# A change to a kernel

A Trainium2 kernel in Tile. Each change is traced through the code before it is run; then its result is given, and at the end why.

## The inputs

From the reference program:

~~~python
kernel_name = 'mk_xattn_seq_d2_seqx_r4_f62b4f'
~~~

The reference program's inputs, by name, type and shape:

~~~text
x: float32 [8, 256, 512]
ctx_2048: float32 [8, 256, 512]
mask_1x1xSxS2_fc1: float32 [1, 1, 256, 256]
mask_Bx1xSxS2_ff1: float32 [8, 1, 256, 256]
L0_xattn_ln1_s: float32 [512]
L0_xattn_ln1_b: float32 [512]
L0_xattn_w_qkv: float32 [512, 1536]
L0_xattn_b_qkv: float32 [1536]
L0_xattn_w_ao: float32 [512, 512]
L0_xattn_b_ao: float32 [512]
L0_xattn_ln2_s: float32 [512]
L0_xattn_ln2_b: float32 [512]
L0_xattn_w_q: float32 [512, 512]
L0_xattn_b_q: float32 [512]
L0_xattn_w_kv: float32 [512, 1024]
L0_xattn_b_kv: float32 [1024]
L0_xattn_w_co: float32 [512, 512]
L0_xattn_b_co: float32 [512]
L0_xattn_ln3_s: float32 [512]
L0_xattn_ln3_b: float32 [512]
L0_xattn_w1: float32 [512, 2048]
L0_xattn_b1: float32 [2048]
L0_xattn_w2: float32 [2048, 512]
L0_xattn_b2: float32 [512]
L1_xattn_ln1_w: float32 [512]
L1_xattn_ln1_b: float32 [512]
L1_xattn_ln2_w: float32 [512]
L1_xattn_ln2_b: float32 [512]
L1_xattn_maa_x: float32 [512]
L1_xattn_maa_w1: float32 [512, 160]
L1_xattn_maa_w2: float32 [5, 32, 512]
L1_xattn_maa_stack: float32 [1, 5, 512]
L1_xattn_time_decay: float32 [512]
L1_xattn_td_w1: float32 [512, 64]
L1_xattn_td_w2: float32 [64, 512]
L1_xattn_u: float32 [32, 16, 1]
L1_xattn_Wr: float32 [512, 512]
L1_xattn_Wk: float32 [512, 512]
L1_xattn_Wv: float32 [512, 512]
L1_xattn_Wg: float32 [512, 512]
L1_xattn_Wo: float32 [512, 512]
L1_xattn_gn_w: float32 [512]
L1_xattn_gn_b: float32 [512]
L1_xattn_ffn_maa_k: float32 [512]
L1_xattn_ffn_maa_r: float32 [512]
L1_xattn_Wfk: float32 [512, 512]
L1_xattn_Wfr: float32 [512, 512]
L1_xattn_Wfv: float32 [512, 512]
~~~

## The kernel

This version passes the check below. Parts that the changes do not touch are left out, as marked.

~~~python
from contextlib import ExitStack, nullcontext
import concourse.bass as bass
import concourse.tile as tile
from concourse import mybir
from concourse._compat import with_exitstack
F32 = mybir.dt.float32
F32R = mybir.dt.float32r
AF = mybir.ActivationFunctionType
ALU = mybir.AluOpType
AX = mybir.AxisListType
PSUM = bass.MemoryType.PSUM
DRAM = bass.MemoryType.DRAM
I32 = mybir.dt.int32
P = 128
D = 512
KC = 4
T = 256
EPS = 1e-5
CV = {}
_at = 0
for _n, _w in (
    ("ln1s", 4), ("ln1b", 4), ("bqkv", 12), ("ln2s", 4), ("ln2b", 4), ("bq", 4), ("bkv", 8),
    ("ln3s", 4), ("ln3b", 4), ("b1", 16), ("n1w", 4), ("n1b", 4), ("n2w", 4), ("n2b", 4),
    ("maax", 4), ("stack", 20), ("fmk", 4), ("fmr", 4), ("gnw", 4), ("gnb", 4),
):
    CV[_n] = (_at, _w)
    _at += _w
NCV = _at
RV = {n: i for i, n in enumerate(("bao", "bco", "b2", "td"))}
def slots(text):
    r = {}
    for item in text.split():
        name, at = item.split(":")
        r[name] = []
        for part in at.split(","):
            lo, _, hi = part.partition("-")
            r[name] += [f"{lo[0]}{i}" for i in range(int(lo[1:]), int((hi or lo)[1:]) + 1)]
    return r
SLOTS = {
    "attn": slots(
        "x:a0,a1 xr:a2 y:a3 u:a4-a7 s:a8-a11 v:a12,a13 ch:a14 cl:a15 stk:a16-a21 "
        "w:a16-a23 w1:d1,d3 e:b0-b3 pt:a22-a25 rb:b9 mc:d0,d1 mn:d2,d3 row:b8 sums:c0 mx:c1 rs_:c2 rsp:c3 cp:c4,c6"
    ),
    "mlp": slots("w:a8-a11 x:a0,a1 xr:a2 y:a3 u:a4-a7 hf:a12,a13 hid:a16-a23 row:b8"),
    "time": slots(
        "w:a24,a25 x:a0 xs:a4-a7 y:a3 s:a8-a11 m2h:d0 m2g:a14,a15 n:b0,b1 d2:b9 m1:d1 xn:d2 xa:d3,a13 xb:d5 "
        "in:a16-a19 ob:a12 vm:a20,a21 r0t:a22 sts:a23 on_:a2 "
        "ks:b2,b3 X:a24,a25 A:a1 sq:b8 cm:c2 gr:c3 dts:c6 s0t:c7"
    ),
    "chan": slots(
        "w:a6,a7 yn:a0,d1 g:d3 x4:a14 x5:a15 s:a8-a11,a3,a13 xs:a4,a5 kk:a6,a7 rr:b0,b1 kf:d0,d2"
    ),
}
SEQ = (
    "a0 b0 a1 e0 c0 b1 a2 e1 c1 d0 b2 a3 e2 c2 d1 b3 a4 e3 c3 d2 b4 a5 e4 c4 d3 b5 a6 e5 c5 d4 b6 a7 e6 c6 b7 "
    "e7 p0 o0 p1 t0 o1 d5 c7 p2 k0 r0 t1 v0 o2 p3 k1 r1 d6 t2 v1 o3 p4 k2 r2 t3 v2 o4 p5 k3 r3 d7 "
    "t4 v3 o5 p6 k4 r4 t5 v4 o6 p7 k5 r5 t6 v5 o7 k6 r6 t7 v6 k7 r7 v7"
)
BANKS = {
    "attn": slots("mm:k0,k1 sc:k2,k3 tr:k4,k5 cx:k6,k7"),
    "mlp": slots("tp:k4,k5 o:k0-k3 out:k6,k7"),
    "time": slots("tp:k2,k3 o:k0,k1 lo:k4 wtp:k5 up:k6,k7"),
    "chan": slots("tp:k2,k4 o:k5 o2:k1,k3,k0"),
}
AT = {
    "a": -0.5, "b": -8.75, "e": 1.8, "c": -9.5, "d": -9.3,
    "t": 6.5, "v": 7.65, "o": 5.8, "p": 4.9, "k": 7.05, "r": 7.2,
}
PACE = 1000
def r32(ap):
    return ap.bitcast(F32)
@with_exitstack
def block_kernel(ctx: ExitStack, tc: tile.TileContext, a: dict, out: bass.AP):
    nc = tc.nc
    NB = out.shape[0]
    V, S, G, TE = nc.vector, nc.scalar, nc.gpsimd, nc.tensor
    const = ctx.enter_context(tc.tile_pool(name="const", bufs=1))
    dram = ctx.enter_context(tc.tile_pool(name="dram", bufs=1, space=DRAM))
    wpool = ctx.enter_context(tc.tile_pool(name="w", bufs=4))
    wst = ctx.enter_context(tc.tile_pool(name="wst", bufs=2))
    wk = ctx.enter_context(tc.tile_pool(name="wk", bufs=1))
    psp = ctx.enter_context(tc.tile_pool(name="ps", bufs=1, space=PSUM))
    w = wst.tile([P, D], F32, name="w")
    nc.sync.dma_start(out=w[:, 0:P], in_=a["ident"])
    identr = const.tile([P, P], F32R, name="ident")
    V.tensor_copy(identr, w[:, 0:P])
    ident = r32(identr)
    cv = const.tile([P, NCV], F32, name="cv")
    nc.sync.dma_start(out=cv, in_=a["cvec"])
    pm = const.tile([P, 4], F32, name="pm")
    nc.sync.dma_start(out=pm, in_=a["pmask"])
    hl = const.tile([P, 2], F32, name="hl")
    nc.sync.dma_start(out=hl, in_=a["hilo"])
    pick = const.tile([8, P], F32R, name="pick")
    w = wst.tile([P, D], F32, name="w")
    nc.sync.dma_start(out=w[0:8, 0:P], in_=a["pick"])
    V.tensor_copy(pick, w[0:8, 0:P])
    nhalf = const.tile([P, 2], F32, name="nhalf")
    G.memset(nhalf, -0.5)
    def c(name, i):
        at, _ = CV[name]
        return cv[:, at + i : at + i + 1]
    phase, turn = [""], {}
    def wt(name, shape, dt=F32):
        tag = name
        if name in SLOTS[phase[0]]:
            tags = SLOTS[phase[0]][name]
            i = turn.get((phase[0], name), 0)
            turn[phase[0], name] = i + 1
            tag = tags[i % len(tags)]
        return wk.tile(shape, dt, name=name, tag=tag)
    def bank(kind, shape):
        kind = {"attn": {"tp": "mm", "o": "mm", "out": "mm"}, "time": {"mp": "tp"}}.get(phase[0], {}).get(kind, kind)
        tags = BANKS[phase[0]][kind]
        i = turn.get((phase[0], kind, "bank"), 0)
        turn[phase[0], kind, "bank"] = i + 1
        return psp.tile(shape, F32, name=kind, tag=tags[i % len(tags)])
    def load_row(name, tag="row"):
        t = wt(tag, [P, D])
        nc.sync.dma_start(out=t, in_=a["rvec"][RV[name] : RV[name] + 1, :].broadcast_to([P, D]))
        return t
    def centred(w, n, m=None):
        m = wt("cm", [P, n]) if m is None else m
        w3 = w.rearrange("p (h j) -> p h j", j=16)
        V.tensor_reduce(m, w3, AX.X, ALU.add)
        V.scalar_tensor_tensor(w3, m.unsqueeze(2).broadcast_to([P, n, 16]), -1.0 / 16.0, w3, ALU.mult, ALU.add)
    def load_unit(src, tag="w", centre=False, heads=False):
        hi, lo = wpool.tile([P, KC, D], F32R, name="whi"), wpool.tile([P, KC, D], F32R, name="wlo")
        n = 2 if SLOTS[phase[0]][tag][0][0] == "a" else 1
        for k in range(0, KC, n):
            w = wt(tag, [P, n, D])
            if heads:
                for i in range(4):
                    nc.sync.dma_start(out=w[32 * i : 32 * i + 32, 0, :], in_=src[P * i + 32 * k : P * i + 32 * k + 32, :])
            else:
                nc.sync.dma_start(out=w, in_=src[k * P : (k + n) * P, :].rearrange("(k p) d -> p k d", p=P))
            if centre:
                centred(w.rearrange("p k d -> p (k d)"), n * 32)
            S.copy(hi[:, k : k + n, :], w)
            V.tensor_tensor(lo[:, k : k + n, :], w, r32(hi[:, k : k + n, :]), ALU.subtract)
        return hi, lo
    def by_heads(name, i):
        t = wt("cp", [P, KC])
        for hm in range(4):
            for hc in range(4):
                nc.sync.dma_start(out=t[32 * hc : 32 * hc + 32, hm : hm + 1], in_=c(name, i + hc)[32 * hm : 32 * hm + 32, :])
        return t
    latest = [None]
    def mm3(o, ah, al, bh, bl, first, last):
        TE.matmul(o, ah, bh, start=first, stop=False)
        TE.matmul(o, ah, bl, start=False, stop=False)
        latest[0] = TE.matmul(o, al, bh, start=False, stop=last)
    def layernorm(x, xn=None, act=False):
        st = wt("st", [P, 2, 6])
        mv = wt("mv", [P, 2, 2])
        for t in range(2):
            V.bn_stats(st[:, t, :], x[:, t, :])
            V.bn_aggr(mv[:, t, :], st[:, t, :])
        rstd = wt("rstd", [P, 2])
        G.tensor_scalar(rstd, mv[:, :, 1], EPS, None, ALU.add)
        G.tensor_tensor(rstd, rstd, nhalf, ALU.pow)
        xn = x if xn is None else xn
        if act:
            nm = wt("nm", [P, 2])
            S.activation(nm, mv[:, :, 0], AF.Copy, scale=-1.0)
            for t in range(2):
                S.activation(nm[:, t : t + 1], nm[:, t : t + 1], AF.Copy, scale=rstd[:, t : t + 1])
                S.activation(xn[:, t, :], x[:, t, :], AF.Identity, bias=nm[:, t : t + 1], scale=rstd[:, t : t + 1])
            return xn
        for t in range(2):
            V.tensor_scalar(xn[:, t, :], x[:, t, :], mv[:, t, 0:1], rstd[:, t : t + 1], ALU.subtract, ALU.mult)
        return xn
    def to_t(xn, emit, kind="tp", behind=nullcontext):
        for k2 in range(2):
            tp = bank(kind, [P, 2, T])
            for kk in range(2):
                for t in range(2):
                    with behind():
                        latest[0] = TE.transpose(tp[:, kk, t * P : (t + 1) * P], xn[t][:, (2 * k2 + kk) * P : (2 * k2 + kk + 1) * P], ident)
            emit(k2, tp)
    def both(x):
        return [x[:, t, :] for t in range(2)]
    def split(y, eng=None, tag="s"):
        hi = wt(tag, [P, KC, T], F32R)
        lo = wt(tag, [P, KC, T], F32R)
        S.copy(hi, y)
        (eng or V).tensor_tensor(lo, y, r32(hi), ALU.subtract)
        return hi, lo
    def split_t(x, tag="s"):
        hi = wt(tag, [P, KC, T], F32R)
        lo = wt(tag, [P, KC, T], F32R)
        def emit(k2, tp):
            sl = slice(2 * k2, 2 * k2 + 2)
            S.copy(hi[:, sl, :], tp)
            V.tensor_tensor(lo[:, sl, :], tp, r32(hi[:, sl, :]), ALU.subtract)
        to_t(both(x), emit)
        return hi, lo
    def affine_t(xn, y, sname, bname):
        def emit(k2, tp):
            for kk in range(2):
                k = 2 * k2 + kk
                S.activation(y[:, k, :], tp[:, kk, :], AF.Identity, bias=c(bname, k), scale=c(sname, k))
        to_t(both(xn), emit)
        return y
    def ln_t(x, sname, bname):
        return split(affine_t(layernorm(x), wt("y", [P, KC, T]), sname, bname), G, "u")
    def proj_t(w, xt, emit, kind="o", noc=4, pairs=False):
        (wh, wl), (xh, xl) = w, xt
        for o2 in range(noc // 2):
            o = bank(kind, [P, 2, T])
            for oo in range(2):
                oc = 2 * o2 + oo
                cs = slice(oc * P, (oc + 1) * P)
                for k in range(KC):
                    mm3(o[:, oo, :], wh[:, k, cs], wl[:, k, cs], xh[:, k, :], xl[:, k, :], k == 0, k == KC - 1)
                if not pairs:
                    emit(oc, o[:, oo, :])
            if pairs:
                emit(slice(2 * o2, 2 * o2 + 2), o)
    def proj_n(ws, xts, emit, kind="o"):
        for t in range(2):
            ts = slice(t * P, (t + 1) * P)
            o = bank(kind, [P, D])
            n = len(ws)
            for u in range(n):
                (wh, wl), (xh, xl) = ws[u], xts[u]
                for k in range(KC):
                    mm3(o, xh[:, k, ts], xl[:, k, ts], wh[:, k, :], wl[:, k, :], u == 0 and k == 0, u == n - 1 and k == KC - 1)
            emit(t, o)
    def tok(ap):
        return ap.rearrange("(t p) d -> p t d", p=P)
    def load_x(src, tag):
        x = wt(tag, [P, 2, D])
        nc.sync.dma_start(out=x, in_=tok(src))
        return x
    def add_row(x, r):
        for t in range(2):
            G.tensor_tensor(x[:, t, :], x[:, t, :], r, ALU.add)
    def residual_out(ws, xts, base, dst):
        proj_n(ws, xts, lambda t, o: V.tensor_tensor(base[:, t, :], o, base[:, t, :], ALU.add), "out")
        nc.sync.dma_start(out=tok(dst), in_=base)
    def dtile(name, shape):
        return dram.tile(shape, F32, name=name)
    def mask_terms(src):
        m = wst.tile([P, D], F32, name="w").rearrange("p (t k) -> p t k", t=2)
        nc.sync.dma_start(out=m, in_=src.rearrange("(t p) k -> p t k", p=P))
        mc = wt("mc", [P, 2, T])
        mn = wt("mn", [P, 2, T])
        G.tensor_scalar(mc, m, -1.0 / (32.0 ** 0.5), None, ALU.mult)
        G.tensor_scalar(mn, m, 1.0, -10000.0, ALU.subtract, ALU.mult)
        return mc, mn
    def qk_t(w, xt, bname, b0):
        hi = wt("s", [P, KC, T], F32R)
        lo = wt("s", [P, KC, T], F32R)
        def emit(oc, o):
            S.activation(hi[:, oc, :], o, AF.Identity, bias=c(bname, b0 + oc))
            V.scalar_tensor_tensor(lo[:, oc, :], o, c(bname, b0 + oc), r32(hi[:, oc, :]), ALU.add, ALU.subtract)
        proj_t(w, xt, emit)
        return hi, lo
    def v_n(w, xt):
        v = wt("v", [P, 2, D])
        proj_n([w], [xt], lambda t, o: S.copy(v[:, t, :], o))
        return v
    def stack(q, k):
        qs, ks = [], []
        for hm in range(4):
            for t, parts, got in ((q, (0, 0, 1, 1), qs), (k, (0, 1, 0, 1), ks)):
                d = wt("stk", [P, KC, T], F32R)
                for i, part in enumerate(parts):
                    nc.sync.dma_start(out=r32(d)[32 * i : 32 * i + 32], in_=r32(t[part])[32 * hm : 32 * hm + 32])
                got.append(d)
        return qs, ks
    def attend(qs, ks, v, mc, mn, cp):
        hi = wt("ch", [P, KC, T], F32R)
        lo = wt("cl", [P, KC, T], F32R)
        for h2 in range(2):
            cx = bank("cx", [P, 2, T])
# ... lines 278 to 302 left out
                def product(kk, hc):
                    h = 4 * hc + hm
                    return TE.matmul(cx[32 * hc : 32 * hc + 32, kk2, :], v[:, kk, 32 * h : 32 * h + 32], pts[hc][:, kk, :], start=kk == 0, stop=kk == 1)
# ... lines 306 to 335 left out
    x2 = [dtile(f"x2_{b}", [T, D]) for b in range(NB)]
    x2p = [dtile(f"x2p_{b}", [T, D]) for b in range(NB)]
    x3 = [dtile(f"x3_{b}", [T, D]) for b in range(NB)]
    x5 = [dtile(f"x5_{b}", [T, D]) for b in range(NB)]
    gt = [dtile(f"gt_{b}", [P, KC, T]) for b in range(NB)]
    yg = [dtile(f"yg_{b}", [T, D]) for b in range(NB)]
    W = {}
    class SelfAttention:
        slots = "attn"
        def a(self, b, _):
            x = load_x(a["x"][b], "x")
            if b == 0:
                for i, n in enumerate(("q", "k", "v")):
                    W[0, n] = load_unit(a["wqkv"][:, i * D : (i + 1) * D])
                W["mask"] = mask_terms(a["smask"][0, 0])
            return ln_t(x, "ln1s", "ln1b")
        def b(self, b, xt):
            q = qk_t(W[0, "q"], xt, "bqkv", 0)
            k = qk_t(W[0, "k"], xt, "bqkv", 4)
            s = stack(q, k)
            return s, v_n(W[0, "v"], xt)
        def c(self, b, got):
            if b == 0:
                W[0, "o"] = load_unit(a["wao"], "w1", heads=True)
                W[0, "cp"] = by_heads("bqkv", 8)
            s, v = got
            return attend(*s, v, *W["mask"], W[0, "cp"])
        def d(self, b, cx):
            if b == 0:
                W[0, "row"] = load_row("bao")
            x = load_x(a["x"][b], "xr")
            add_row(x, W[0, "row"])
            residual_out([W[0, "o"]], [cx], x, x1[b])
    class CrossAttention:
        slots = "attn"
        def a(self, b, _):
            if b == 0:
                W[1, "k"] = load_unit(a["wkv"][:, 0:D], "w1")
                W[1, "v"] = load_unit(a["wkv"][:, D : 2 * D], "w1")
                W[1, "q"] = load_unit(a["wq"], "w1")
            et = split_t(load_x(a["ctx"][b], "x"), "u")
            return et, ln_t(load_x(x1[b], "x"), "ln2s", "ln2b")
        def b(self, b, got):
            et, xt = got
            mask = mask_terms(a["cmask"][b, 0])
            k = qk_t(W[1, "k"], et, "bkv", 0)
            v = v_n(W[1, "v"], et)
            q = qk_t(W[1, "q"], xt, "bq", 0)
            return mask, stack(q, k), v
        def c(self, b, got):
            if b == 0:
                W[1, "o"] = load_unit(a["wco"], "w1", heads=True)
                W[1, "cp"] = by_heads("bkv", 4)
            mask, s, v = got
            return attend(*s, v, *mask, W[1, "cp"])
        def d(self, b, cx):
            if b == 0:
                W[1, "row"] = load_row("bco")
            x = load_x(x1[b], "xr")
            add_row(x, W[1, "row"])
            residual_out([W[1, "o"]], [cx], x, x2[b])
    class Mlp:
        slots = "mlp"
        def __init__(self, half):
            self.half = half
        def a(self, b, _):
            h0 = self.half * 1024
            if b == 0:
                self.w1 = [load_unit(a["w1"][:, h0 + u * D : h0 + (u + 1) * D]) for u in range(2)]
            return ln_t(load_x(x2[b], "x"), "ln3s", "ln3b")
        def b(self, b, xt):
            return xt
        def c(self, b, xt):
            h0 = self.half * 1024
            if b == 0:
                self.w2 = [load_unit(a["w2"][h0 + u * D : h0 + (u + 1) * D, :]) for u in range(2)]
            hs = []
            for u in range(2):
                hf = wt("hf", [P, KC, T])
                hh = wt("hid", [P, KC, T], F32R)
                hl = wt("hid", [P, KC, T], F32R)
                def emit(oc, o):
                    S.activation(hf[:, oc, :], o, AF.Gelu_apprx_tanh, bias=c("b1", self.half * 8 + u * 4 + oc))
                    V.tensor_copy(hh[:, oc, :], hf[:, oc, :])
                    V.tensor_tensor(hl[:, oc, :], hf[:, oc, :], r32(hh[:, oc, :]), ALU.subtract)
                proj_t(self.w1[u], xt, emit)
                hs.append((hh, hl))
            return hs
        def d(self, b, hs):
            x = load_x((x2p if self.half else x2)[b], "xr")
            if self.half == 0:
                if b == 0:
                    self.row = load_row("b2")
                add_row(x, self.row)
            residual_out(self.w2, hs, x, x2p[b] if self.half == 0 else x3[b])
    last = [None]
    def behind():
        return nullcontext() if last[0] is None else tc.issue_after(last[0].ins)
    def shifted(xc, st, b, sx):
        G.tensor_tensor(sx[:, :, 1:], xc[:, :, : T - 1], xc[:, :, 1:], ALU.subtract)
        G.tensor_tensor(sx[:, :, 0:1], st[:, :, b : b + 1], xc[:, :, 0:1], ALU.subtract)
        return sx
    def heads(ap):
        return ap.rearrange("p t (h j) -> p (t h) j", j=16)
    def to_dram(src, dst, t):
        nc.sync.dma_start(out=dst[:, t * P : (t + 1) * P, :].rearrange("e p d -> p e d"), in_=src.rearrange("p (e d) -> p e d", e=8))
    def staged(shape):
        return wst.tile(shape, F32, name="w")
    class TimeMix:
        slots = "time"
        def a(self, b, _):
            if b == 0:
                for n in "gkvr":
                    W[n] = load_unit(a["w" + n], centre=n == "v")
                W["st1"] = wt("st1", [P, KC, NB])
                nc.sync.dma_start(out=W["st1"], in_=a["st1"])
                self.weights()
                ones5 = wt("n", [P, 5, 32])
                G.memset(ones5, 0.0)
                G.memset(ones5[:, :, 0:2], 1.0)
                self.xn = wt("xn", [P, 5, 4, 32], F32R)
                S.copy(self.xn[:, :, 3, :], ones5)
            xc = affine_t(layernorm(load_x(x3[b], "x"), act=True), wt("xs", [P, KC, T]), "n1w", "n1b")
            sx = shifted(xc, W["st1"], b, wt("xs", [P, KC, T]))
            xn = self.xn
            xs_ = [wt("xa", [P, 4, T], F32R), wt("xb", [P, 1, T], F32R)]
            for t in range(2):
                ts = slice(t * P, (t + 1) * P)
                lo_ps = bank("lo", [P, 160])
                for k in range(KC):
                    TE.matmul(lo_ps, xc[:, k, ts], W["m1"][:, k, :], start=k == 0, stop=False)
                for k in range(KC):
                    TE.matmul(lo_ps, sx[:, k, ts], W["m1x"][:, k, :], start=False, stop=k == KC - 1)
                tf = lo_ps.rearrange("p (f j) -> p f j", f=5)
                S.activation(tf, tf, AF.Tanh)
                S.copy(xn[:, :, 0, :], tf)
                S.copy(xn[:, :, 1, :], tf)
                V.tensor_tensor(xn[:, :, 2, :], tf, r32(xn[:, :, 0, :]), ALU.subtract)
                for i, (f0, n) in enumerate(((0, 4), (4, 1))):
                    tp = bank("lo", [P, n, P])
                    for ff in range(n):
                        TE.transpose(tp[:, ff, :].bitcast(F32R), xn[:, f0 + ff].rearrange("p r j -> p (r j)"), identr)
                    S.copy(xs_[i][:, :, ts], tp)
            return xc, sx, xs_
        def weights(self):
            md = wt("m1", [P, KC, 384])
            W["m1"], W["m1x"], W["d1"] = md[:, :, 0:160], md[:, :, 160:320], md[:, :, 320:384]
            nc.sync.dma_start(out=W["m1"], in_=a["maa1"].rearrange("(k p) n -> p k n", p=P))
            nc.sync.dma_start(out=W["d1"], in_=a["td1"].rearrange("(k p) n -> p k n", p=P))
            for k in range(KC):
                V.tensor_scalar(W["m1x"][:, k, :], W["m1"][:, k, :], c("maax", k), None, ALU.mult)
            W["m2"] = []
            for g in range(3):
                w2 = wt(("m2h", "m2g", "m2g")[g], [P, (1, 2, 2)[g], D], F32R)
                for i in range((1, 2, 2)[g]):
                    f = (0, 1, 3)[g] + i
                    W["m2"].append(w2[:, i, :])
                    w = wst.tile([P, D], F32, name="w")
                    G.memset(w, 0.0)
                    for r in range(3):
                        nc.sync.dma_start(out=w[32 * r : 32 * r + 32, :], in_=a["maa2"][32 * f : 32 * f + 32, :])
                    for r in range(2):
                        nc.sync.dma_start(out=w[96 + r : 97 + r, :], in_=a["stackr"][f : f + 1, :])
                    S.copy(w2[:, i, :], w)
                    wl = wst.tile([P, D], F32, name="w")
                    V.tensor_tensor(wl, w, r32(w2[:, i, :]), ALU.subtract)
                    V.tensor_scalar(w2[:, i, :], r32(w2[:, i, :]), hl[:, 0:1], None, ALU.mult)
                    V.scalar_tensor_tensor(w2[:, i, :], wl, hl[:, 1:2], r32(w2[:, i, :]), ALU.mult, ALU.add)
            W["d2"] = wt("d2", [P, D])
            nc.sync.dma_start(out=W["d2"][0:64, :], in_=a["td2"])
            nc.sync.dma_start(out=W["d2"][64:65, :], in_=a["rvec"][RV["td"] : RV["td"] + 1, :])
            W["ubc"] = wt("ubc", [P, 64])
            nc.sync.dma_start(out=W["ubc"], in_=a["ubc"])
        def mixed(self, got, f, emit):
            xc, sx, xs_ = got
            for k2 in range(2):
                mp = bank("mp", [P, 2, T])
                for kk in range(2):
                    cs = slice((2 * k2 + kk) * P, (2 * k2 + kk + 1) * P)
                    TE.matmul(mp[:, kk, :], W["m2"][f][:, cs], xs_[f // 4][:, f % 4, :], start=True, stop=True)
                ks = slice(2 * k2, 2 * k2 + 2)
                V.tensor_tensor(mp, mp, sx[:, ks, :], ALU.mult)
                emit(ks, mp, xc[:, ks, :])
        def mixed_split(self, got, f):
            hi = wt("s", [P, KC, T], F32R)
            lo = wt("s", [P, KC, T], F32R)
            def emit(ks, mp, xc):
                V.tensor_tensor(mp, mp, xc, ALU.add)
                S.copy(hi[:, ks, :], mp)
                V.tensor_tensor(lo[:, ks, :], mp, r32(hi[:, ks, :]), ALU.subtract)
            self.mixed(got, f, emit)
            return hi, lo
        def project(self, got, f, name, b):
            dst = dtile(f"{name}_{b}", [8, T, 64])
            def emit(t, o):
                n = wt("n", [P, D])
                S.copy(n, o)
                to_dram(n, dst, t)
            proj_n([W[name]], [self.mixed_split(got, f)], emit)
            return dst
        def b(self, b, got):
            def emit_g(ks, o):
                th = wt("n", [P, 2, T])
                S.activation(th, o, AF.Tanh, scale=0.5)
                V.scalar_tensor_tensor(th, th, 1.0, o, ALU.add, ALU.mult)
                nc.sync.dma_start(out=gt[b][:, ks, :], in_=th)
            proj_t(W["g"], self.mixed_split(got, 4), emit_g, pairs=True)
            return got, self.project(got, 0, "k", b)
        def e(self, b, got):
# ... lines 545 to 565 left out
            return rd, kd, vd, wd
        def n_tile(self, src, t, name=None):
            n_ = wt(name, [P, D]) if name else staged([P, D])
            nc.sync.dma_start(out=n_.rearrange("p (e d) -> p e d", e=8), in_=src[:, t * P : (t + 1) * P, :].rearrange("e p d -> p e d"))
            return n_
        def c(self, b, got):
            rd, kd, vd, wd = got
            def from_dram(src):
                d_ = wt("in", [P, 16, 64])
                nc.sync.dma_start(out=d_, in_=src.rearrange("e (c t) d -> (e c) t d", t=16))
                return d_
# ... lines 577 to 582 left out
            A = wt("A", [P, 16, 16, 4])
            def part(t, s_, dims):
                return bass.AP(A.tensor, A.offset + 64 * t + 4 * s_, [A.ap[0], *dims])
            X = wt("X", [P, 1024])
# ... lines 587 to 590 left out
            for m in (1, 2, 4, 8):
                nb = 8 // m
                R, K, Wd = (z.rearrange("p (n u) d -> p n u d", n=nb) for z in (rb, kb, wb))
                if m < 4:
                    for i in range(m):
                        X = wt("X", [P, 1024])[:, 0:512]
# ... lines 597 to 603 left out
                else:
                    ni = 16 // m
                    for n in range(nb):
                        for i in range(0, m, ni):
                            t0, s0 = (2 * n + 1) * m + i, 2 * n * m
                            X = wt("X", [P, 1024])
# ... lines 610 to 622 left out
            for t in range(16):
                n = t + 1
                Y = wt("X", [P, 1024])[:, : 64 * n] if t else ob[:, 0, :]
# ... lines 626 to 631 left out
                if t:
                    V.tensor_reduce(ob[:, t, :], Y.rearrange("p (d s) -> p d s", s=n), AX.X, ALU.add)
            def back(src, name):
                dst = dtile(f"{name}_{b}", [8, T, 64])
                nc.sync.dma_start(out=dst.rearrange("e (c t) d -> (e c) t d", t=16), in_=src)
                return dst
# ... lines 638 to 640 left out
        def d(self, b, got):
# ... lines 642 to 654 left out
            ks = [self.n_tile(ksd, t, "ks") for t in range(2)]
# ... lines 656 to 690 left out
            for q in range(4):
# ... lines 692 to 701 left out
                for par in range(2):
                    V.scalar_tensor_tensor(ov, op.rearrange("p t g j c -> p (t g) j c")[:, :, :, par], pm[:, 2 + par : 3 + par], ov, ALU.mult, ALU.add)
            oh = heads(o)
            gn = bank("up", [P, 3, 64])
            for t in range(2):
                sq = wt("sq", [P, D])
                S.activation(sq, o[:, t, :], AF.Square)
                V.tensor_reduce(gn[:, 0, 32 * t : 32 * t + 32], sq.rearrange("p (h j) -> p h j", j=16), AX.X, ALU.add)
            r = rsqrt(gn)
            V.tensor_tensor(oh, oh, r.unsqueeze(2).broadcast_to([P, 64, 16]), ALU.mult)
            nc.sync.dma_start(out=tok(yg[b]), in_=o)
    def rsqrt(gn):
        h, v, y = (gn[:, i, :] for i in range(3))
        r = wt("gr", [P, 64])
        V.tensor_scalar(v, h, 1.0 / 16.0, EPS, ALU.mult, ALU.add)
        V.tensor_scalar(h, v, -0.5, None, ALU.mult)
        V.tensor_scalar(y.bitcast(I32), v.bitcast(I32), 1, None, ALU.logical_shift_right)
        V.tensor_scalar(r.bitcast(I32), y.bitcast(I32), -1.0, 1597463007.0, ALU.mult, ALU.add)
        for i in range(3):
            V.tensor_tensor(y, h, r, ALU.mult)
            V.tensor_tensor(y, y, r, ALU.mult)
            V.scalar_tensor_tensor(v if i == 2 else r, y, 1.5, r, ALU.add, ALU.mult)
        return v
    def in_turn(unit):
        with behind():
            unit()
        last[0] = latest[0]
    def scaled(tp, k2, nm):
        for kk in range(2):
            k = 2 * k2 + kk
            S.activation(tp[:, kk, :], tp[:, kk, :], AF.Identity, bias=c(nm + "b", k), scale=c(nm + "w", k))
        return slice(2 * k2, 2 * k2 + 2)
    def parts():
        return wt("s", [P, KC, T], F32R), wt("s", [P, KC, T], F32R)
    def split_ps(hl_, ks, ps):
        S.copy(hl_[0][:, ks, :], ps)
        V.tensor_tensor(hl_[1][:, ks, :], ps, r32(hl_[0][:, ks, :]), ALU.subtract)
    class ChannelMix:
        slots = "chan"
        def __init__(self):
            self.yt, self.xr, self.xk, self.rr, self.kk = ({} for _ in range(5))
        def p(self, b):
            if b == 0:
                for n in ("o", "fk", "fr", "fv"):
                    W[n] = load_unit(a["w" + n])
                W["st0"] = wt("st0", [P, KC, NB])
                nc.sync.dma_start(out=W["st0"], in_=a["st0"])
            yn = wt("yn", [P, 2, D])
            nc.sync.dma_start(out=yn, in_=tok(yg[b]))
            g = wt("g", [P, KC, T])
            nc.sync.dma_start(out=g, in_=gt[b])
            self.yt[b] = yt = parts()
            def gated(k2, tp):
                ks = scaled(tp, k2, "gn")
                V.scalar_tensor_tensor(tp, tp, 0.5, g[:, ks, :], ALU.mult, ALU.mult)
                split_ps(yt, ks, tp)
            to_t(both(yn), gated)
        def o(self, b):
            x4 = load_x(x3[b], "x4")
            in_turn(lambda: proj_n([W["o"]], [self.yt.pop(b)], lambda t, o: V.tensor_tensor(x4[:, t, :], o, x4[:, t, :], ALU.add), "o2"))
            self.yn = layernorm(x4, wt("yn", [P, 2, D]), act=True)
            nc.sync.dma_start(out=tok(x5[b]), in_=x4)
        def t(self, b):
            self.xr[b], self.xk[b] = xr, xk = parts(), parts()
            def mixes(k2, tp):
                ks = scaled(tp, k2, "n2")
                both_ = wt("xs", [P, 2, 2, T])
                xc, sx = both_[:, 0], both_[:, 1]
                S.copy(xc, tp)
                V.tensor_tensor(sx[:, :, 1:], tp[:, :, : T - 1], xc[:, :, 1:], ALU.subtract)
                V.tensor_tensor(sx[:, :, 0:1], W["st0"][:, ks, b : b + 1], tp[:, :, 0:1], ALU.subtract)
                for nm, y, hl_ in (("fmr", bank("o", [P, 2, T]), xr), ("fmk", tp, xk)):
                    for kk in range(2):
                        V.scalar_tensor_tensor(y[:, kk, :], sx[:, kk, :], c(nm, 2 * k2 + kk), tp[:, kk, :], ALU.mult, ALU.add)
                    split_ps(hl_, ks, y)
            in_turn(lambda: to_t(both(self.yn), mixes))
        def r(self, b):
            self.rr[b] = rr = [wt("rr", [P, D]) for t in range(2)]
            in_turn(lambda: proj_n([W["fr"]], [self.xr.pop(b)], lambda t, o: S.activation(rr[t], o, AF.Tanh, scale=0.5), "o2"))
        def k(self, b):
            kh = wt("kk", [P, KC, T], F32R)
            kl = wt("kk", [P, KC, T], F32R)
            self.kk[b] = kh, kl
            def emit3(ks, o):
                kf = wt("kf", [P, 2, T])
                S.activation(kf, o, AF.Relu)
                V.scalar_tensor_tensor(o, o, 0.0, kf, ALU.max, ALU.mult)
                S.copy(kh[:, ks, :], o)
                V.tensor_tensor(kl[:, ks, :], o, r32(kh[:, ks, :]), ALU.subtract)
            in_turn(lambda: proj_t(W["fk"], self.xk.pop(b), emit3, "o2", pairs=True))
        def v(self, b):
            rr, x4 = self.rr.pop(b), load_x(x5[b], "x5")
            def emit4(t, o):
                V.scalar_tensor_tensor(o, rr[t], 1.0, o, ALU.add, ALU.mult)
                V.scalar_tensor_tensor(x4[:, t, :], o, 0.5, x4[:, t, :], ALU.mult, ALU.add)
            in_turn(lambda: proj_n([W["fv"]], [self.kk.pop(b)], emit4, "o2"))
            nc.sync.dma_start(out=tok(out[b]), in_=x4)
    jobs = [(ph, b) for ph in (SelfAttention(), CrossAttention(), Mlp(0), Mlp(1)) for b in range(NB)]
    tm, cm = TimeMix(), ChannelMix()
    got = {}
    def run(ph, stage, b, key):
        phase[0] = ph.slots
        got[key] = getattr(ph, stage)(b, got.get(key))
    seq = SEQ.split()
    def mix(n):
        for _ in range(min(n, len(seq))):
            stage, b = seq[0][0], int(seq.pop(0)[1:])
            if not base:
                base.append(tc.cur_priority)
            with tc.high_priority(tc.cur_priority - base[0] - int(PACE * (b + AT[stage]))):
                if stage in "potrkv":
                    phase[0] = cm.slots
                    getattr(cm, stage)(b)
                else:
                    run(tm, stage, b, ("t", b))
    base = []
    for i in range(-2, len(jobs) + 1):
        for stage, j in (("c", i), ("d", i - 1), ("b", i + 1), ("a", i + 2)):
            if 0 <= j < len(jobs):
                ph, b = jobs[j]
                run(ph, stage, b, j)
        if i >= len(jobs) - 2:
            mix(1 + (i == len(jobs) - 1))
    mix(len(seq))
def _arrays(inp):
    import numpy as np
# ... lines 828 to 831 left out
    cvec = np.concatenate(
        [cols(v) for v in (
            l0("ln1_s"), l0("ln1_b"), l0("b_qkv"), l0("ln2_s"), l0("ln2_b"), l0("b_q"), l0("b_kv"),
            l0("ln3_s"), l0("ln3_b"), l0("b1"), l1("ln1_w"), l1("ln1_b"), l1("ln2_w"), l1("ln2_b"),
            l1("maa_x"), l1("maa_stack"), l1("ffn_maa_k"), l1("ffn_maa_r"), l1("gn_w"), l1("gn_b"),
        )], axis=1)
    rvec = np.stack([l0("b_ao"), l0("b_co"), l0("b2"), l1("time_decay")])
    p = np.arange(P)
    pmask = np.stack([(p // 16) % 2 == 0, (p // 16) % 2 == 1, (p // 16) % 2 == 0, (p // 16) % 2 == 1], 1).astype(np.float32)
    pick = (np.arange(8)[:, None] % 4 == p[None, :] // 32).astype(np.float32)
    bmask = (p[:, None] % 32 // 8 == np.arange(32)[None, :] // 8).astype(np.float32)
    hi = (p < 32) | ((p >= 64) & (p < 97))
    ctx = f["ctx_2048"]
    nb = ctx.shape[0]
    st = lambda i: ctx[:, i, :].reshape(nb, KC, P).transpose(2, 1, 0)
    r = {
        "x": f["x"], "ctx": ctx, "smask": f["mask_1x1xSxS2_fc1"], "cmask": f["mask_Bx1xSxS2_ff1"],
        "ident": np.eye(P, dtype=np.float32), "cvec": cvec, "rvec": rvec, "pmask": pmask, "pick": pick, "bmask": bmask, "hilo": np.stack([hi, ~hi], 1).astype(np.float32), "stackr": l1("maa_stack").reshape(5, D),
        "wqkv": l0("w_qkv"), "wao": l0("w_ao"), "wq": l0("w_q"), "wkv": l0("w_kv"), "wco": l0("w_co"),
        "w1": l0("w1"), "w2": l0("w2"),
# ... lines 852 to 857 left out
def kernel(**inputs):
# ... lines 859 to 863 left out
    args = {k: nc.dram_tensor(f"in_{k}", v.shape, mybir.dt.from_np(v.dtype), kind="ExternalInput").ap() for k, v in arrays.items()}
    shape = np.shape(inputs["x"])
    out = nc.dram_tensor("out_0", shape, F32, kind="ExternalOutput").ap()
# ... lines 867 to 871 left out
~~~

## The check

Each version is built for the chip and then run in the instruction-level simulator with its race detector on. The run must end, and the outputs must be finite and agree with the reference within bounds. A version can fail by a data race, a semaphore race, a deadlock, NaN or inf, wrong values, a read of memory that it has not written, or a refusal by the build. The simulator fills memory that was never written with NaN and refuses most reads of bytes that still belong to an earlier tile. Tile gives a tile its slot at its first write; tiles of one tag take their slots in the order in which the code first writes them, while other ready work may be reordered; a deadlock over slots is found when the kernel is built.

## Change 1, to the kernel above

~~~diff
--- before.py
+++ after.py
@@ -41,31 +41,36 @@
         "x:a0,a1 xr:a2 y:a3 u:a4-a7 s:a8-a11 v:a12,a13 ch:a14 cl:a15 stk:a16-a21 "
         "w:a16-a23 w1:d1,d3 e:b0-b3 pt:a22-a25 rb:b9 mc:d0,d1 mn:d2,d3 row:b8 sums:c0 mx:c1 rs_:c2 rsp:c3 cp:c4,c6"
     ),
-    "mlp": slots("w:a8-a11 x:a0,a1 xr:a2 y:a3 u:a4-a7 hf:a12,a13 hid:a16-a23 row:b8"),
+    "mlp": slots("w:a8-a11 x:a0,a1 xr:b2,b3 y:a3 u:a4-a7 hid:a16-a23 row:b8 ps:a24,a25 ph:a12,a13 pl:a14,a15"),
+    "mlp2": slots("x:a0 xr:b0,b1 y:a3 u:a4-a7 hid:a8-a11"),
     "time": slots(
         "w:a24,a25 x:a0 xs:a4-a7 y:a3 s:a8-a11 m2h:d0 m2g:a14,a15 n:b0,b1 d2:b9 m1:d1 xn:d2 xa:d3,a13 xb:d5 "
         "in:a16-a19 ob:a12 vm:a20,a21 r0t:a22 sts:a23 on_:a2 "
-        "ks:b2,b3 X:a24,a25 A:a1 sq:b8 cm:c2 gr:c3 dts:c6 s0t:c7"
+        "ks:b2,b3 X:a24,a25 A:a1 sq:b2,b3 cm:c2 gr:c3 dts:c6 s0t:c7"
     ),
     "chan": slots(
-        "w:a6,a7 yn:a0,d1 g:d3 x4:a14 x5:a15 s:a8-a11,a3,a13 xs:a4,a5 kk:a6,a7 rr:b0,b1 kf:d0,d2"
+        "yn:a0,d1 g:d3 x4:a14 x5:a15 s:a8-a11,a3,a13 xs:a4,a5 kk:a6,a7 rr:b0,b1 kf:d0,d2"
     ),
 }
 SEQ = (
-    "a0 b0 a1 e0 c0 b1 a2 e1 c1 d0 b2 a3 e2 c2 d1 b3 a4 e3 c3 d2 b4 a5 e4 c4 d3 b5 a6 e5 c5 d4 b6 a7 e6 c6 b7 "
-    "e7 p0 o0 p1 t0 o1 d5 c7 p2 k0 r0 t1 v0 o2 p3 k1 r1 d6 t2 v1 o3 p4 k2 r2 t3 v2 o4 p5 k3 r3 d7 "
-    "t4 v3 o5 p6 k4 r4 t5 v4 o6 p7 k5 r5 t6 v5 o7 k6 r6 t7 v6 k7 r7 v7"
+    "a0 b0 a1 e0 c0 b1 a2 e1 c1 d0 b2 a3 e2 c2 d1 b3 e3 f4 f5 h4 c3 d2 f6 h5 f7 h6 i4 h7 i5 j4 i6 j5 d3 i7 j6 a4 j7 b4 a5 e4 c4 b5 "
+    "a6 e5 c5 d4 b6 a7 e6 c6 d5 b7 e7 p0 o0 p1 t0 o1 p2 k0 r0 t1 v0 o2 c7 p3 k1 r1 t2 v1 o3 p4 k2 r2 d6 t3 v2 o4 p5 k3 r3 "
+    "t4 v3 o5 p6 k4 r4 d7 t5 v4 o6 p7 k5 r5 t6 v5 o7 k6 r6 t7 v6 k7 r7 v7"
 )
+FIRST = 4
 BANKS = {
     "attn": slots("mm:k0,k1 sc:k2,k3 tr:k4,k5 cx:k6,k7"),
     "mlp": slots("tp:k4,k5 o:k0-k3 out:k6,k7"),
+    "mlp2": slots("tp:k4 o:k0-k3"),
     "time": slots("tp:k2,k3 o:k0,k1 lo:k4 wtp:k5 up:k6,k7"),
     "chan": slots("tp:k2,k4 o:k5 o2:k1,k3,k0"),
 }
 AT = {
     "a": -0.5, "b": -8.75, "e": 1.8, "c": -9.5, "d": -9.3,
-    "t": 6.5, "v": 7.65, "o": 5.8, "p": 4.9, "k": 7.05, "r": 7.2,
+    "f": 2.0, "h": 4.2, "i": 6.0, "j": 8.2,
+    "t": 16.5, "v": 17.65, "o": 15.8, "p": 14.9, "k": 17.05, "r": 17.2,
 }
+LATER = {"a": 10, "b": 10, "e": 10}
 PACE = 1000
 def r32(ap):
     return ap.bitcast(F32)
@@ -110,7 +115,7 @@
             tag = tags[i % len(tags)]
         return wk.tile(shape, dt, name=name, tag=tag)
     def bank(kind, shape):
-        kind = {"attn": {"tp": "mm", "o": "mm", "out": "mm"}, "time": {"mp": "tp"}}.get(phase[0], {}).get(kind, kind)
+        kind = {"attn": {"tp": "mm", "o": "mm", "out": "mm"}, "mlp2": {"out": "o"}, "time": {"mp": "tp"}}.get(phase[0], {}).get(kind, kind)
         tags = BANKS[phase[0]][kind]
         i = turn.get((phase[0], kind, "bank"), 0)
         turn[phase[0], kind, "bank"] = i + 1
@@ -124,8 +129,25 @@
         w3 = w.rearrange("p (h j) -> p h j", j=16)
         V.tensor_reduce(m, w3, AX.X, ALU.add)
         V.scalar_tensor_tensor(w3, m.unsqueeze(2).broadcast_to([P, n, 16]), -1.0 / 16.0, w3, ALU.mult, ALU.add)
-    def load_unit(src, tag="w", centre=False, heads=False):
+    kept = {}
+    def keep(name, k, n, hi, lo):
+        if name not in kept:
+            kept[name] = dtile(f"{name}_hi", [P, KC, D]), dtile(f"{name}_lo", [P, KC, D])
+        for dst, part in zip(kept[name], (hi, lo)):
+            nc.sync.dma_start(out=dst[:, k : k + n, :], in_=r32(part))
+    def split_ahead(name, src, k):
+        w, hi, lo = wt("ps", [P, 2, D]), wt("ph", [P, 2, D], F32R), wt("pl", [P, 2, D], F32R)
+        nc.sync.dma_start(out=w, in_=src[k * P : (k + 2) * P, :].rearrange("(k p) d -> p k d", p=P))
+        S.copy(hi, w)
+        V.tensor_tensor(lo, w, r32(hi), ALU.subtract)
+        keep(name, k, 2, hi, lo)
+    def load_unit(src, tag="w", centre=False, heads=False, name=None):
         hi, lo = wpool.tile([P, KC, D], F32R, name="whi"), wpool.tile([P, KC, D], F32R, name="wlo")
+        if name in kept:
+            for k in range(0, KC, 2):
+                for part, src_ in zip((hi, lo), kept[name]):
+                    nc.sync.dma_start(out=r32(part[:, k : k + 2, :]), in_=src_[:, k : k + 2, :])
+            return hi, lo
         n = 2 if SLOTS[phase[0]][tag][0][0] == "a" else 1
         for k in range(0, KC, n):
             w = wt(tag, [P, n, D])
@@ -138,6 +160,8 @@
                 centred(w.rearrange("p k d -> p (k d)"), n * 32)
             S.copy(hi[:, k : k + n, :], w)
             V.tensor_tensor(lo[:, k : k + n, :], w, r32(hi[:, k : k + n, :]), ALU.subtract)
+            if name:
+                keep(name, k, n, hi[:, k : k + n, :], lo[:, k : k + n, :])
         return hi, lo
     def by_heads(name, i):
         t = wt("cp", [P, KC])
@@ -145,6 +169,8 @@
             for hc in range(4):
                 nc.sync.dma_start(out=t[32 * hc : 32 * hc + 32, hm : hm + 1], in_=c(name, i + hc)[32 * hm : 32 * hm + 32, :])
         return t
+    def dtile(name, shape):
+        return dram.tile(shape, F32, name=name)
     latest = [None]
     def mm3(o, ah, al, bh, bl, first, last):
         TE.matmul(o, ah, bh, start=first, stop=False)
@@ -186,6 +212,9 @@
         S.copy(hi, y)
         (eng or V).tensor_tensor(lo, y, r32(hi), ALU.subtract)
         return hi, lo
+    def split_ps(hl_, ks, ps):
+        S.copy(hl_[0][:, ks, :], ps)
+        V.tensor_tensor(hl_[1][:, ks, :], ps, r32(hl_[0][:, ks, :]), ALU.subtract)
     def split_t(x, tag="s"):
         hi = wt(tag, [P, KC, T], F32R)
         lo = wt(tag, [P, KC, T], F32R)
@@ -202,8 +231,8 @@
                 S.activation(y[:, k, :], tp[:, kk, :], AF.Identity, bias=c(bname, k), scale=c(sname, k))
         to_t(both(xn), emit)
         return y
-    def ln_t(x, sname, bname):
-        return split(affine_t(layernorm(x), wt("y", [P, KC, T]), sname, bname), G, "u")
+    def ln_t(x, sname, bname, act=False):
+        return split(affine_t(layernorm(x, act=act), wt("y", [P, KC, T]), sname, bname), G, "u")
     def proj_t(w, xt, emit, kind="o", noc=4, pairs=False):
         (wh, wl), (xh, xl) = w, xt
         for o2 in range(noc // 2):
@@ -239,8 +268,6 @@
     def residual_out(ws, xts, base, dst):
         proj_n(ws, xts, lambda t, o: V.tensor_tensor(base[:, t, :], o, base[:, t, :], ALU.add), "out")
         nc.sync.dma_start(out=tok(dst), in_=base)
-    def dtile(name, shape):
-        return dram.tile(shape, F32, name=name)
     def mask_terms(src):
         m = wst.tile([P, D], F32, name="w").rearrange("p (t k) -> p t k", t=2)
         nc.sync.dma_start(out=m, in_=src.rearrange("(t p) k -> p t k", p=P))
@@ -395,39 +422,51 @@
             add_row(x, W[1, "row"])
             residual_out([W[1, "o"]], [cx], x, x2[b])
     class Mlp:
-        slots = "mlp"
-        def __init__(self, half):
-            self.half = half
+        def __init__(self, half, first):
+            self.half, self.first = half, first
+            self.slots = "mlp2" if first else "mlp"
         def a(self, b, _):
             h0 = self.half * 1024
-            if b == 0:
-                self.w1 = [load_unit(a["w1"][:, h0 + u * D : h0 + (u + 1) * D]) for u in range(2)]
-            return ln_t(load_x(x2[b], "x"), "ln3s", "ln3b")
+            if b == self.first:
+                self.w1 = [load_unit(a["w1"][:, h0 + u * D : h0 + (u + 1) * D], name=f"w1_{self.half}{u}") for u in range(2)]
+            return ln_t(load_x(x2[b], "x"), "ln3s", "ln3b", act=self.first > 0)
         def b(self, b, xt):
             return xt
         def c(self, b, xt):
             h0 = self.half * 1024
-            if b == 0:
-                self.w2 = [load_unit(a["w2"][h0 + u * D : h0 + (u + 1) * D, :]) for u in range(2)]
+            if b == self.first:
+                self.w2 = [load_unit(a["w2"][h0 + u * D : h0 + (u + 1) * D, :], name=f"w2_{self.half}{u}") for u in range(2)]
+            if b < FIRST - 1:
+                ahead = [(n, k) for n in ("o", "fk", "fr", "fv") for k in (0, 2)]
+                at = 3 * self.half + b
+                for n, k in ahead[8 * at // 6 : 8 * (at + 1) // 6]:
+                    split_ahead("w" + n, a["w" + n], k)
             hs = []
             for u in range(2):
-                hf = wt("hf", [P, KC, T])
                 hh = wt("hid", [P, KC, T], F32R)
                 hl = wt("hid", [P, KC, T], F32R)
-                def emit(oc, o):
-                    S.activation(hf[:, oc, :], o, AF.Gelu_apprx_tanh, bias=c("b1", self.half * 8 + u * 4 + oc))
-                    V.tensor_copy(hh[:, oc, :], hf[:, oc, :])
-                    V.tensor_tensor(hl[:, oc, :], hf[:, oc, :], r32(hh[:, oc, :]), ALU.subtract)
-                proj_t(self.w1[u], xt, emit)
+                def emit(ks, o):
+                    for oo in range(2):
+                        S.activation(o[:, oo, :], o[:, oo, :], AF.Gelu_apprx_tanh, bias=c("b1", self.half * 8 + u * 4 + ks.start + oo))
+                    split_ps((hh, hl), ks, o)
+                proj_t(self.w1[u], xt, emit, pairs=True)
                 hs.append((hh, hl))
             return hs
         def d(self, b, hs):
-            x = load_x((x2p if self.half else x2)[b], "xr")
-            if self.half == 0:
-                if b == 0:
-                    self.row = load_row("b2")
-                add_row(x, self.row)
-            residual_out(self.w2, hs, x, x2p[b] if self.half == 0 else x3[b])
+            if self.half == 0 and b == 0:
+                W["row"] = load_row("b2")
+            src, dst = (x2p, x3) if self.half else (x2, x2p)
+            def emit(t, o):
+                ts = slice(t * P, (t + 1) * P)
+                V.tensor_tensor(xr[t], o, xr[t], ALU.add)
+                nc.sync.dma_start(out=dst[b][ts, :], in_=xr[t])
+            xr = []
+            for t in range(2):
+                xr.append(wt("xr", [P, D]))
+                nc.sync.dma_start(out=xr[t], in_=src[b][t * P : (t + 1) * P, :])
+                if self.half == 0:
+                    G.tensor_tensor(xr[t], xr[t], W["row"], ALU.add)
+            proj_n(self.w2, hs, emit, "out")
     last = [None]
     def behind():
         return nullcontext() if last[0] is None else tc.issue_after(last[0].ins)
@@ -444,9 +483,13 @@
     class TimeMix:
         slots = "time"
         def a(self, b, _):
+            def load_four():
+                for n in "gkvr":
+                    W[n] = load_unit(a["w" + n], centre=n == "v", name="w" + n)
+            if b == FIRST:
+                load_four()
             if b == 0:
-                for n in "gkvr":
-                    W[n] = load_unit(a["w" + n], centre=n == "v")
+                load_four()
                 W["st1"] = wt("st1", [P, KC, NB])
                 nc.sync.dma_start(out=W["st1"], in_=a["st1"])
                 self.weights()
@@ -733,9 +776,6 @@
         return slice(2 * k2, 2 * k2 + 2)
     def parts():
         return wt("s", [P, KC, T], F32R), wt("s", [P, KC, T], F32R)
-    def split_ps(hl_, ks, ps):
-        S.copy(hl_[0][:, ks, :], ps)
-        V.tensor_tensor(hl_[1][:, ks, :], ps, r32(hl_[0][:, ks, :]), ALU.subtract)
     class ChannelMix:
         slots = "chan"
         def __init__(self):
@@ -743,7 +783,7 @@
         def p(self, b):
             if b == 0:
                 for n in ("o", "fk", "fr", "fv"):
-                    W[n] = load_unit(a["w" + n])
+                    W[n] = load_unit(a["w" + n], name="w" + n)
                 W["st0"] = wt("st0", [P, KC, NB])
                 nc.sync.dma_start(out=W["st0"], in_=a["st0"])
             yn = wt("yn", [P, 2, D])
@@ -796,7 +836,8 @@
                 V.scalar_tensor_tensor(x4[:, t, :], o, 0.5, x4[:, t, :], ALU.mult, ALU.add)
             in_turn(lambda: proj_n([W["fv"]], [self.kk.pop(b)], emit4, "o2"))
             nc.sync.dma_start(out=tok(out[b]), in_=x4)
-    jobs = [(ph, b) for ph in (SelfAttention(), CrossAttention(), Mlp(0), Mlp(1)) for b in range(NB)]
+    ml = [[Mlp(half, first) for half in range(2)] for first in (0, FIRST)]
+    jobs = [(ph, b) for ph in (SelfAttention(), CrossAttention()) for b in range(NB)] + [(ph, b) for ph in ml[0] for b in range(FIRST)]
     tm, cm = TimeMix(), ChannelMix()
     got = {}
     def run(ph, stage, b, key):
@@ -808,10 +849,15 @@
             stage, b = seq[0][0], int(seq.pop(0)[1:])
             if not base:
                 base.append(tc.cur_priority)
-            with tc.high_priority(tc.cur_priority - base[0] - int(PACE * (b + AT[stage]))):
+            at = b + AT[stage] + (LATER.get(stage, 0) if b >= FIRST else 0)
+            with tc.high_priority(tc.cur_priority - base[0] - int(PACE * at)):
                 if stage in "potrkv":
                     phase[0] = cm.slots
                     getattr(cm, stage)(b)
+                elif stage in "fhij":
+                    ph = ml[1][stage in "ij"]
+                    for st in "a" if stage in "fi" else "cd":
+                        run(ph, st, b, (stage in "ij", b))
                 else:
                     run(tm, stage, b, ("t", b))
     base = []
~~~

### Trace

**1. The hunks, in order.**
- SLOTS: `mlp` loses `hf`, moves `xr` to b2,b3 and gains `ps` a24,a25, `ph` a12,a13, `pl` a14,a15. New phase `mlp2` uses a0, b0,b1, a3, a4-a7, a8-a11. `sq` goes from b8 to b2,b3. `chan` loses `w`.
- SEQ gains f, h, i, j (MLP for batches 4-7). FIRST = 4. BANKS gains `mlp2` (k4, k0-k3). AT and LATER change priorities.
- `bank` maps mlp2 `out` to `o`.
- `keep`, `split_ahead` and the `name=` path of `load_unit` store split weights in DRAM and reload them.
- `dtile` and `split_ps` move. `ln_t` takes `act`.
- `Mlp` is rewritten: paired emit, Gelu in PSUM, per-tile `xr`, `W["row"]`.
- `TimeMix.a` loads g,k,v,r twice. `ChannelMix.p` loads by name.
- `jobs` becomes 24 entries; `mix` dispatches f, h, i, j.

**2. Names before first use.** mlp2 has no `w` tag, so every weight load there must hit `kept`. First-half instances load `w1_00, w1_01, w2_00, w2_01, w1_10, ...` with `name=`, and `keep` runs for each k, so all are complete before f4. `chan` has no `w` either. Do wo, wfk, wfr, wfv exist whole before p0? `ahead[8 * at // 6 : 8 * (at + 1) // 6]` with at = 0..5 gives 0:1, 1:2, 2:4, 4:5, 5:6, 6:8: all eight (name, k) pairs. For batches 4-7, `b < FIRST - 1` is false. `None in kept` is false, so unnamed loads go the old way. In wv, `centred` runs before the split and `keep` follows it, so the a4 reload gets centred parts.

**3. Legality of the reload.** `nc.sync.dma_start(out=r32(part[:, k : k + 2, :]), in_=src_[...])` is F32 to F32. The Trainium skill's DMA page lets only GpSimd cast and counts an F32R destination as a cast; the bitcast of `part` avoids one. The bytes stored were already rounded when written into the F32R tiles, as with `stack`, which also fills F32R tiles by DMA through `r32(d)`. Legal.

**4. Paired Gelu emit.** `proj_t(..., pairs=True)` fills o[:,0,:] with K=4 steps, then o[:,1,:] with start=True at its k=0. The second start clears written-bits of the whole bank (PSUM page of the Trainium skill), but the first group has ended, so data stays. `emit` gets ks = slice(0,2) then slice(2,4); the bias index is half*8+u*4+ks.start+oo, i.e. 0..15 over both halves. `split_ps` subtracts with one PSUM input and one SBUF input. No fault here.

**5. Mlp.d.** `xr[0]` and `xr[1]` take b2,b3 (b0,b1 in mlp2), 2 KiB each; `proj_n` emits t = 0,1, adds and stores to `dst[b][ts, :]`. Half 0 reads x2 and writes x2p; half 1 reads x2p and writes x3. `W["row"]` is written at Mlp(0), b = 0, on b8 and must live until h7. Who else writes b8 before h7? `row` of attn (earlier) and formerly `sq`, which now sits on b2,b3. Closed.

**6. sq on b2,b3.** In `d`, `ks` takes b2 and b3, and each `sq` waits for one of them. Lines 656-690 are partly unseen, but after `sq` the printed end of `d` uses only gn, r, oh and o, so no printed read of `ks` follows.

**7. Order of DRAM values.** TimeMix a0 sits at i = 22; x3[0] is written by d(20) at i = 21. a1 is at i = 23, x3[1] by d(21) at i = 22. Later: a4 after j4, a5 after j5, a6 after j6, a7 after j7. h_b precedes j_b for x2p. c7 precedes d7; d6 precedes p6, d7 precedes p7; d5 precedes p5. Every e_b precedes c_b. All sixteen f/h/i/j entries appear.

**8. wpool (4 slots each of whi, wlo).** Load order is w1_0 ×2, w2_0 ×2, w1_1 ×2, w2_1 ×2, g k v r, then w1_0, w2_0, w1_1, w2_1, g k v r, o fk fr fv.
- f4 needs two slots: g,k,v,r are last used in b3 and e3, both before f4. h4 takes the other two.
- i4 stands before h7, yet needs slots of w1_0, which h7 still reads. Can h7 run without i4's load? h7 needs u from f7 (a6,a7), hid a8-a11, xr b0,b1, banks k0-k3. i4's tiles (x a0, y a3, u a4,a5, bank k4) do not depend on w1_1, and a4,a5 are freed by h6. So h7 runs, the slots free, and the load follows.
- a4 before j7 has the same form: g,k wait for j7's `c`, v,r for its `d`. a4's own xs are a4,a5 (freed by j6), its banks k2-k4; its pieces that j7 could queue behind (k2,k3 transposes) need no weights.
- p0's four wait for b7 and e7, both earlier.

**9. First split_ahead against job 15.** At i = 16, c(16) is written before d(15), and c(16) writes `pl` on a14, still `ch` of job 15. Is there a cycle? The `pl` write waits for d(15). d(15) needs a2, b8, W[1,"o"] and banks k0,k1, which c(16)'s `o` tiles hold first. Those need w1_0 (slots of cross k and v, used last in b(15), before a(16) in the code) and hid a16-a23, none of which waits for `pl`. The second w2 unit waits for W[1,"o"] likewise, and no product before d(16) reads it. The waiting subtract is merely held while other ready work goes on. No cycle.

**10. Start of TimeMix against the last jobs.** a0 uses a24,a25 and a12-a15 neighbours after c(22)'s last ps/ph/pl (at = 5), whose DMAs come earlier in the code. xs of a0 is a4,a5, used by job 22, done in c(22); a1's a6,a7 by job 23, done in c(23), earlier. v and r wait for d(23), which needs b2,b3 and k6,k7; the printed a0, b0 and a1 take none of those.

**11. Tiles alive across stages.** u pairs: f4 a4,a5; f5 a6,a7; f6 after h4; f7 after h5; i4 after h6; i5 after h7; i6 after j4; i7 after j5. xs: a5 takes a6,a7 after j7; a6 after e4; a7 after e5. xb (d5 alone) is read in b: a5 after b4, a6 after b5, a7 after b6. xa: a6 after e4. hid a8-a11 follows e3's `s`, and b4 follows j7. m1 on d1 and m2g on a14,a15 end at e7, before chan's `yn` and `x4`. The chan pattern yn/s/rr/kk: t0 before o1, v0 before r1 and k1, o1 before p2. In SBUF, c7, d6, d7 use printed tags a12, a16-a25, b2,b3, a1, a2, c3, c6, c7, apart from chan's.

**12. Space and dispatch.** No new SBUF tag appears and no slot grows: ps/ph/pl are 4 KiB on 4 KiB tags, xr 2 KiB on b tags. "f", "h", "i", "j" are not in "potrkv"; keys (False, 4) and (True, 4) collide with nothing, and `for st in "a" if ... else "cd"` gives a, or c then d.

**13. Weighing.** Every suspicion closed. The riskiest new access is the load of w1_1 at i4 into slots still read by h7, closed by h7 depending on no tile queued behind that load. The unseen parts of `e`, `d` and `attend` leave some doubt about b0-b3 use; a slot deadlock would be the likeliest failure. The forecast is that the version passes.

Verdict before the run: it passes the check (chance of passing: 80 in 100).

### Result

The version passed the check.

## Why change 1 passed

A near version deadlocked:

~~~text
DeadlockException: Deadlock detected!
Tile s0t_13746 (needed by I-13747, InstDMACopy from kernel.py::696) is waiting for a slot of tag 'c7' of pool 'wk' (bufs=1); all of that tag's slots are held by s0t_12925.
Tile dts_13743 (needed by I-13744, InstMemset from kernel.py::693) is waiting for a slot of tag 'c6' of pool 'wk' (bufs=1); all of that tag's slots are held by dts_12922.
Tile whi_14364 (needed by I-14366, InstDMACopy from kernel.py::149) is waiting for a slot of tag 'whi' (without tag= or offset=, a tile's tag is its name) of pool 'w' (bufs=4); all of that tag's slots are held by whi_11536, whi_11552, whi_11568, whi_11590.
[cut]
~~~

From that version to this one:

~~~diff
--- before.py
+++ after.py
@@ -43,5 +43,5 @@
     ),
     "mlp": slots("w:a8-a11 x:a0,a1 xr:b2,b3 y:a3 u:a4-a7 hid:a16-a23 row:b8 ps:a24,a25 ph:a12,a13 pl:a14,a15"),
-    "mlp2": slots("x:a0 xr:b0,b1 y:a3 u:a4-a7 hid:a8-a11,a13,d3"),
+    "mlp2": slots("x:a0 xr:b0,b1 y:a3 u:a4-a7 hid:a8-a11"),
     "time": slots(
         "w:a24,a25 x:a0 xs:a4-a7 y:a3 s:a8-a11 m2h:d0 m2g:a14,a15 n:b0,b1 d2:b9 m1:d1 xn:d2 xa:d3,a13 xb:d5 "
@@ -54,5 +54,5 @@
 }
 SEQ = (
-    "a0 b0 a1 e0 c0 b1 a2 e1 c1 d0 b2 a3 e2 c2 d1 b3 e3 f4 f5 h4 c3 d2 f6 h5 f7 h6 i4 h7 i5 j4 i6 j5 d3 i7 j6 a4 b4 j7 a5 e4 c4 b5 "
+    "a0 b0 a1 e0 c0 b1 a2 e1 c1 d0 b2 a3 e2 c2 d1 b3 e3 f4 f5 h4 c3 d2 f6 h5 f7 h6 i4 h7 i5 j4 i6 j5 d3 i7 j6 a4 j7 b4 a5 e4 c4 b5 "
     "a6 e5 c5 d4 b6 a7 e6 c6 d5 b7 e7 p0 o0 p1 t0 o1 p2 k0 r0 t1 v0 o2 c7 p3 k1 r1 t2 v1 o3 p4 k2 r2 d6 t3 v2 o4 p5 k3 r3 "
     "t4 v3 o5 p6 k4 r4 d7 t5 v4 o6 p7 k5 r5 t6 v5 o7 k6 r6 t7 v6 k7 r7 v7"
@@ -437,7 +437,7 @@
             if b == self.first:
                 self.w2 = [load_unit(a["w2"][h0 + u * D : h0 + (u + 1) * D, :], name=f"w2_{self.half}{u}") for u in range(2)]
-            elif not self.first:
+            if b < FIRST - 1:
                 ahead = [(n, k) for n in ("o", "fk", "fr", "fv") for k in (0, 2)]
-                at = 3 * self.half + b - 1
+                at = 3 * self.half + b
                 for n, k in ahead[8 * at // 6 : 8 * (at + 1) // 6]:
                     split_ahead("w" + n, a["w" + n], k)
~~~

The place that could most easily have broken is where the weight pieces split ahead meet TimeMix. `split_ahead` writes `pl` on a14,a15 and `ph` on a12,a13. `weights()` in a0 puts `m2g` on a14,a15, and `mixed` reads it up to the last batch.

The passing version issues pieces only under `if b < FIRST - 1:`, with `at = 3 * self.half + b`. The last ones (at = 5, two pieces) stand in c(22), at i = 22, before the `mix` call that emits a0.

The near version skips b = 0 and uses `b - 1`, so the same two pieces fall in c(23), at i = 23, after a0. By turn they take `ph` a12 and a13, `pl` a14 and a15. Their subtract waits for `m2g`. Meanwhile `ph` holds a12, which `ob` of c0 needs, and a13, which `xa` of a1 needs. `m2g` cannot end without a1, since `mixed` of batch 1 reads it too: a cycle, and c0 is held with it.

The message fits, though it does not name `pl` or `m2g` before `[cut]`. Likely d1's `s0t` and `dts` wait for those of d0, which waits for c0; four `whi` tiles with rising numbers, likely g,k,v,r of a0, still block f4. The diff also drops a13,d3 from the `hid` of `mlp2` and puts j7 before b4; both act only after f4 in SEQ, so they do not explain this message, though b4 before j7 would close a cycle of its own. The deciding rule, that tiles of one tag are first written in code order, comes from the stated check.

On a chip. No chip run of this version is shown, and a pass in the simulator leaves that open.

The trace in hindsight. The forecast was right. Step 10 decided it: "after c(22)'s last ps/ph/pl (at = 5), whose DMAs come earlier in the code". With at = 3 + 2 = 5 at i = 22, the pieces precede a0, which is what the near version breaks. Step 10 did not name `m2g` on a14,a15 as the tile that would have held them; step 11 does place it there until e7. Step 13 ranked the w1_1 load at i4 as riskiest instead. One detail is false: step 6 calls lines 656-690 partly unseen, but the listing leaves all of them out. The pass settles step 9's held subtract and step 8's reload order in this build. Steps 6 and 13 rested partly on left-out lines of `d`, `e` and `attend`.

To carry over. When work is issued ahead on slots that a later phase fills with long-lived tiles, find the last trip that issues it and check that it stands in the code before that phase's first write of those tags.
